# A change to a kernel

A Trainium2 kernel in raw Bass. Each change is traced through the code before it is run; then its result is given, and at the end why.

## The inputs

The reference program's inputs, by name, type and shape:

~~~text
x: float32 [128, 64, 256]
cond_1024: float32 [128, 256]
L0_cond_Wx: float32 [256, 256]
L0_cond_Wh: float32 [256, 256]
L0_cond_b: float32 [256]
L1_cond_weight: float32 [1, 256, 256, 1]
L2_cond_Wz: float32 [512, 256]
L2_cond_bz: float32 [256]
L2_cond_Wr: float32 [512, 256]
L2_cond_br: float32 [256]
L2_cond_Wh: float32 [512, 256]
L2_cond_bh: float32 [256]
L2_cond_Wp: float32 [256, 256]
L2_cond_bp: float32 [256]
L3_cond_w_W: float32 [512, 512]
L3_cond_w_b: float32 [512]
L3_cond_wx_W: float32 [256, 256]
L3_cond_wx_b: float32 [256]
L3_cond_wh_W: float32 [256, 256]
L3_cond_wh_b: float32 [256]
~~~

## The kernel

This version passes the check below. Parts that the changes do not touch are left out, as marked.

~~~python
import concourse.bass as bass
from concourse import mybir
from concourse.alu_op_type import AluOpType as ALU
from contextlib import ExitStack
F32 = mybir.dt.float32
F16 = mybir.dt.float16
I32 = mybir.dt.int32
ACT = mybir.ActivationFunctionType
AX = mybir.AxisListType.X
P = 128
D = 256
KC = D // P
UNROLL = 4
class Count:
    def __init__(self, eng, first):
        self.eng, self.first, self.known = eng, first, {}
    def __call__(self, k):
        if isinstance(self.first, int):
            return self.first + k
        if k not in self.known:
            self.known[k] = self.eng.snap(self.first + k)
        return self.known[k]
def build_kernel(nc, a, out):
    B, T, _ = a["x"].shape
    L = T * D // D
    assert B == P and T % UNROLL == 0 and a["x"].shape[2] == D
    GROUPS = T // UNROLL
    W_EXP, A_EXP = 14, 9
    H_SCALE = 2.0 ** 15
    CW = KC * D
    Z0, R0, C0, G0, P0, MX0, MH0, CHUNKS = 0, 2, 4, 6, 10, 11, 12, 14
    XMAX, HMAX = CHUNKS, CHUNKS + 1
    S0, SZ, SR, SC, SG, SP, SM, SA = range(8)
    NS = 8
    ctx = ExitStack()
    with ctx:
        def sb(name, shape, dt=F32):
            return ctx.enter_context(nc.sbuf_tensor(name, shape, dt))
        def sem(name):
            return ctx.enter_context(nc.semaphore(name))
        X = sb("X", [P, T * D])
        X_il = X[:, :].rearrange("p (i l) -> p i l", l=L)
        stage = sb("stage", [P, 2, D])
        xT = sb("xT", [P, 2, KC, B])
        ident = sb("ident", [P, P])
        ones = sb("ones", [P, D])
        warm = sb("warm", [P, 1])
        cond = sb("cond", [P, D])
        condT = sb("condT", [P, KC, B])
        condT2 = sb("condT2", [P, KC, B])
        wx0 = sb("wx0", [P, KC, D])
        wh0 = sb("wh0", [P, KC, D])
        b0 = sb("b0", [P, KC])
        wx0_s = sb("wx0_s", [P, KC, D])
        wh0_hi = sb("wh0_hi", [P, KC, D], F16)
# ... lines 56 to 60 left out
        h0T = sb("h0T", [P, 2, KC, B])
        h0_hi = sb("h0_hi", [P, KC, B], F16)
# ... lines 63 to 73 left out
        W = sb("W", [P, CHUNKS * CW])
# ... lines 75 to 126 left out
        banks = [ctx.enter_context(nc.psum_tensor(f"bank{i}", [P, 512], F32)) for i in range(8)]
        pre = banks[0:2]
        tin = banks[2:4]
# ... lines 130 to 134 left out
        def step_at(bank, j):
            return lambda f: bank[:, (2 * f + j % 2) * B:(2 * f + j % 2 + 1) * B]
        def pair_at(bank):
            return lambda f: bank[:, 2 * f * B:2 * (f + 1) * B]
        def alone_at(bank):
            return lambda f: bank[:, f * B:(f + 1) * B]
        def chunked(tile):
            return tile.rearrange("p (c b) -> p c b", b=B)
        x_loaded = sem("x_loaded")
        wx_loaded = sem("wx_loaded")
        cond_loaded = sem("cond_loaded")
        wh_loaded = sem("wh_loaded")
# ... lines 147 to 153 left out
        staged = sem("staged")
        x_transposed = sem("x_transposed")
        xT_ready = sem("xT_ready")
# ... lines 157 to 159 left out
        rnn_h = [sem(f"rnn_h{k}") for k in range(KC)]
        rnn_hi = [sem(f"rnn_hi{k}") for k in range(KC)]
        rnn_lo = [sem(f"rnn_lo{k}") for k in range(KC)]
        rnn_peaks = sem("rnn_peaks")
        rnn_peaks_shared = sem("rnn_peaks_shared")
        rnn_scale = sem("rnn_scale")
        rnn_w_ready = sem("rnn_w_ready")
# ... lines 167 to 230 left out
        def valid(t, off=0):
            return t is None or 0 <= t + off < T
        def split(t, off=0):
            return t is None or t + off >= UNROLL
        block = ctx.enter_context(nc.Block())
        @block.sync
        def _(sp):
            GC = UNROLL * D
            xv = a["x"].rearrange("b t d -> b (t d)")
            ov = out.rearrange("b t d -> b (t d)")
            sp.dma_start(X[:, 0:GC], xv[:, 0:GC]).then_inc(x_loaded, 16)
            sp.wait_ge(x_loaded, 16)
            sp.dma_start(X[:, GC:2 * GC], xv[:, GC:2 * GC]).then_inc(x_loaded, 16)
            for first, name, n in ((Z0, "L2_cond_Wz", 2), (R0, "L2_cond_Wr", 2), (C0, "L2_cond_Wh", 2),
                                   (G0, "L3_cond_w_W", 4), (P0, "L2_cond_Wp", 1), (MX0, "L3_cond_wx_W", 1),
                                   (MH0, "L3_cond_wh_W", 1)):
                src = a[name].rearrange("(c p) n -> p c n", p=P)
                sp.dma_start(W[:, first * CW:(first + n) * CW].rearrange("p (c n) -> p c n", n=src.shape[2]),
                             src).then_inc(weights_loaded, 16)
            for dst, name in ((bz, "L2_cond_bz"), (br, "L2_cond_br"), (bc, "L2_cond_bh"), (bp, "L2_cond_bp"),
                              (bg, "L3_cond_w_b"), (bx, "L3_cond_wx_b"), (bm, "L3_cond_wh_b")):
                sp.dma_start(dst[:, :], a[name].rearrange("(c p) -> p c", p=P),
                             allow_slow_non_contiguous=True).then_inc(weights_loaded, 16)
            with sp.Fori(2, GROUPS) as g:
                sp.wait_ge(x_loaded, g * 16)
                sp.dma_start(X[:, bass.ds(g * GC, GC)], xv[:, bass.ds(g * GC, GC)]).then_inc(x_loaded, 16)
            sp.wait_ge(x4_nat, UNROLL)
            sp.dma_start(ov[:, 0:GC], X[:, 0:GC]).then_inc(stored, 16)
            with sp.Fori(1, GROUPS) as g:
                sp.wait_ge(x4_nat, g * UNROLL + UNROLL)
                sp.dma_start(ov[:, bass.ds(g * GC, GC)], X[:, bass.ds(g * GC, GC)]).then_inc(stored, 16)
            sp.wait_ge(stored, 16 * GROUPS)
        @block.gpsimd
        def _(pool):
            pool.memset(ident[:, :], 0.0).then_inc(ident_zero, 1)
            pool.memset(W[:, (CHUNKS - 1) * CW:], 0.0).then_inc(pad_ready, 1)
            pool.memset(ones[:, :], 1.0).then_inc(ones_ready, 1)
            pool.wait_ge(ident_zero, 1)
            pool.affine_select(out=ident[:, :], in_=ident[:, :], compare_op=ALU.not_equal, fill=1.0,
                               base=0, pattern=[[-1, P]], channel_multiplier=1).then_inc(ident_ready, 1)
            def rnn(t, j, n, pos):
                if valid(t, 3):
                    s = (j + 3) % 2
                    if t is None or t + 3 >= 2:
                        pool.wait_ge(x_transposed, n(2))
                    if (j + 3) % UNROLL == 0:
                        if t is None:
                            pool.wait_ge(x_loaded, (pos + 3) * (16 // UNROLL) + 16)
                        else:
                            pool.wait_ge(x_loaded, 16 * ((t + 3) // UNROLL + 1))
                    pool.tensor_tensor(stage[:, s, :], X[:, bass.ds((pos + 3) * D, D)], ones[:, :],
                                       ALU.mult).then_inc(staged, 1)
            pool.wait_ge(ones_ready, 1)
            for t in range(-3, UNROLL):
                rnn(t, t % UNROLL, lambda k, t=t: t + k, t)
                if t == 1:
                    pool.wait_ge(condT_ready, 1)
                    pool.tensor_tensor(condT2[:, :, :], condT[:, :, :], condT[:, :, :], ALU.mult)
                    pool.wait_ge(w1T_ready, 1)
                    pool.tensor_tensor(w1T2[:, :, :], w1T[:, :, :], w1T[:, :, :], ALU.mult
                                       ).then_inc(squares_ready, 1)
                if t == 0:
                    pool.wait_ge(rnn_peaks, 1)
                    pool.partition_all_reduce(peak0_all[:, :], peak0[:, :], P, bass.bass_isa.ReduceOp.max
                                              ).then_inc(rnn_peaks_shared, 1)
            with pool.Fori(1, GROUPS - 1) as i:
                base = Count(pool, i * UNROLL)
                for j in range(UNROLL):
                    rnn(None, j, lambda k, j=j: base(j + k), i * UNROLL + j)
            def share_peaks(nth, first, end):
                pool.wait_ge(peaks_ready, nth)
                pool.partition_all_reduce(peak_all[:, first:end], peak[:, first:end], P,
                                          bass.bass_isa.ReduceOp.max).then_inc(peaks_shared, 1)
            rnn(T - UNROLL, 0, lambda k: T - UNROLL + k, T - UNROLL)
            share_peaks(1, 0, CHUNKS)
            def modulate(t, j, n, pos):
                if valid(t, 2):
                    if t is None or t >= 0:
                        pool.wait_ge(e_transposed, n(1))
                    pool.tensor_tensor(ey[:, j % 2, :], X_il[:, :, bass.ds(pos + 2, 1)], cond[:, :],
                                       ALU.mult).then_inc(ey_ready, 1)
# ... lines 312 to 320 left out
            for t in range(T - UNROLL, T):
                modulate(t, t % UNROLL, lambda k, t=t: t + k, t)
            def bring(pos, ahead, slot, freed):
                if freed is not None:
                    pool.wait_ge(x2_transposed, freed)
                pool.tensor_tensor(stage[:, slot % 2, :], X[:, bass.ds((pos + ahead) * D, D)], ones[:, :],
                                   ALU.mult).then_inc(staged2, 1)
            def gates(t, j, n, pos):
                if valid(t):
                    h = h2p[:, :] if j == 0 and (t is None or t > 0) else h2[:, (j + 1) % 2, :]
# ... lines 331 to 364 left out
        def _(act):
            act.dma_start(wx0[:, :, :], a["L0_cond_Wx"].rearrange("(c p) n -> p c n", p=P)).then_inc(wx_loaded, 16)
            act.dma_start(cond[:, :], a["cond_1024"]).then_inc(cond_loaded, 16)
            act.dma_start(wh0[:, :, :], a["L0_cond_Wh"].rearrange("(c p) n -> p c n", p=P)).then_inc(wh_loaded, 16)
            act.dma_start(b0[:, :], a["L0_cond_b"].rearrange("(c p) -> p c", p=P),
                          allow_slow_non_contiguous=True).then_inc(b0_loaded, 16)
            act.dma_start(w1[:, :, :], a["L1_cond_weight"].rearrange("e (c p) i f -> p c (e i f)", p=P)
                          ).then_inc(w1_loaded, 16)
            act.wait_ge(ones_ready, 1)
            nc.scalar.activation(warm[:, :], ones[:, 0:1], ACT.Sigmoid)
            def rnn(t, j, n, pos):
                if valid(t):
                    act.wait_ge(rnn_sum, n(1))
                    for f in range(KC):
                        nc.scalar.activation(h0T[:, j % 2, f, :], pre[j % 2][:, f * B:(f + 1) * B], ACT.Tanh,
                                             bias=b0[:, f:f + 1], scale=undo0[:, :] if split(t) else 1.0
                                             ).then_inc(rnn_h[f], 1)
                if split(t, 1) and valid(t, 1):
                    for f in range(KC):
                        act.wait_ge(rnn_h[f], n(1))
                        nc.scalar.activation(h0_hi[:, f, :], h0T[:, j % 2, f, :], ACT.Copy, scale=H_SCALE
                                             ).then_inc(rnn_hi[f], 1)
            act.wait_ge(b0_loaded, 16)
            for t in range(UNROLL):
                if t == UNROLL - 1:
                    act.wait_ge(rnn_scale, 1)
                    nc.scalar.activation(wx0_s[:, :, :], wx0[:, :, :], ACT.Copy, scale=scale0[:, :]
                                         ).then_inc(rnn_w_ready, 1)
                rnn(t, t % UNROLL, lambda k, t=t: t + k, t)
                if t == UNROLL - 3:
                    act.wait_ge(w1_transposed, 1)
                    nc.scalar.activation(w1T[:, :, :].rearrange("p c n -> p (c n)"), setup_ps[1][:, 0:CW], ACT.Copy
                                         ).then_inc(w1T_ready, 1)
                if t == UNROLL - 2:
                    act.wait_ge(rnn_scale, 1)
                    nc.scalar.activation(wh0_hi[:, :, :], wh0[:, :, :], ACT.Copy, scale=scale[:, S0:S0 + 1]
                                         ).then_inc(rnn_w_ready, 1)
            with act.Fori(1, GROUPS - 1) as i:
                base = Count(act, i * UNROLL)
                for j in range(UNROLL):
                    rnn(None, j, lambda k, j=j: base(j + k), i * UNROLL + j)
            for t in range(T - UNROLL, T):
                rnn(t, t % UNROLL, lambda k, t=t: t + k, t)
            def modulate(t, j, n, pos):
                if valid(t, 2):
                    act.wait_ge(e_transposed, n(3))
                    nc.scalar.activation(eyT[:, j % 2, :, :].rearrange("p c b -> p (c b)"),
                                         tin[j % 2][:, 0:KC * B], ACT.Copy).then_inc(eyT_ready, 1)
            for t in range(-2, UNROLL):
                modulate(t, t % UNROLL, lambda k, t=t: t + k, t)
            act.wait_ge(scales_ready, 1)
            act.wait_ge(weights_loaded, 16 * 14)
            with act.Fori(1, GROUPS - 1) as i:
                base = Count(act, i * UNROLL)
                done = act.snap(i)
                for j in range(UNROLL):
                    modulate(None, j, lambda k, j=j: base(j + k), i * UNROLL + j)
                    chunk = W[:, bass.ds(i * CW - CW, CW)]
                    if j == 0:
                        nc.scalar.activation(chunk, chunk, ACT.Copy,
                                             scale=chunk_scale[:, bass.ds(i - 1, 1)]).then_inc(w_scaled, 1)
                    if j == 2:
                        act.wait_ge(w_scaled, done)
# ... lines 428 to 432 left out
            def gate(dst, src, func, column, b, ready):
                for f in range(KC):
                    last = nc.scalar.activation(dst[:, f * B:(f + 1) * B], src(f), func,
                                                bias=b[:, f:f + 1], scale=undo_sum[:, column:column + 1])
                last.then_inc(ready, 1)
            def candidate(steps):
                act.wait_ge(mem_ready, steps)
                gate(mT, alone_at(mem), ACT.Tanh, SM, bx, m_ready)
            def gates(t, j, n, pos):
                if valid(t):
                    act.wait_ge(r_sum, n(1))
# ... lines 444 to 467 left out
                if valid(t) and j == UNROLL - 1 and (t is None or t < T - 1):
                    act.wait_ge(p_sum, (t + 1) // UNROLL if t is not None else known["nth"])
                    gate(pT, alone_at(P_ps), ACT.Tanh, SP, bp, p_ready)
                if j % 2 and valid(t, -2):
# ... lines 472 to 476 left out
                base = Count(act, i * UNROLL)
                known["nth"] = act.snap(i + 1)
                for j in range(UNROLL):
                    gates(None, j, lambda k, j=j: base(j + k), i * UNROLL + j)
            for t in range(T - UNROLL, T + 4):
                gates(t, t % UNROLL, lambda k, t=t: t + k, t)
        @block.vector
        def _(dve):
            def rnn(t, j, n, pos):
                if valid(t, 2):
                    dve.wait_ge(x_transposed, n(3))
                    nc.vector.tensor_copy(xT[:, j % 2, :, :].rearrange("p c b -> p (c b)"),
                                          tin[j % 2][:, 0:KC * B]).then_inc(xT_ready, 1)
                if split(t, 1) and valid(t, 1):
                    for f in range(KC):
                        dve.wait_ge(rnn_hi[f], n(-UNROLL + 2))
                        nc.vector.scalar_tensor_tensor(h0_lo[:, f, :], h0T[:, j % 2, f, :], H_SCALE,
                                                       h0_hi[:, f, :], ALU.mult, ALU.subtract
                                                       ).then_inc(rnn_lo[f], 1)
                if t == -2:
                    dve.wait_ge(cond_transposed, 1)
                    nc.vector.tensor_copy(condT[:, :, :].rearrange("p c b -> p (c b)"), setup_ps[0][:, 0:KC * B]
                                          ).then_inc(condT_ready, 1)
                if valid(t, -1):
                    dve.wait_ge(h_transposed, n(0))
                    x1 = X[:, bass.ds((pos - 1) * D, D)]
                    nc.vector.tensor_tensor(x1, tout[(j + 1) % 2][:, 0:D], x1, ALU.add).then_inc(x1_ready, 1)
                if valid(t, -2):
                    dve.wait_ge(x1_ready, n(-1))
                    nc.vector.tensor_reduce(xmax[:, bass.ds(pos - 2, 1)], X[:, bass.ds((pos - 2) * D, D)],
                                            AX, ALU.max, apply_absolute_value=True).then_inc(xmax_ready, 1)
            chain = [0]
            def link(ins):
                chain[0] += 1
                ins.then_inc(setup_step, 1)
                dve.wait_ge(setup_step, chain[0])
            def flat(tile):
                return tile[:, :, :].rearrange("p c n -> p (c n)")
            def first_guess():
                dve.wait_ge(norm_sum, 1)
                link(nc.vector.tensor_scalar(norm_v[:, :], setup_ps[0][:, 0:D], 1.0 / D, 1e-8, ALU.mult, ALU.add))
                link(nc.vector.tensor_scalar(norm_r[:, :].bitcast(I32), norm_v[:, :].bitcast(I32), -0.5,
                                             float(0x5F3759DF), ALU.mult, ALU.add))
            def refine():
                link(nc.vector.tensor_tensor(norm_q[:, :], norm_r[:, :], norm_r[:, :], ALU.mult))
                link(nc.vector.scalar_tensor_tensor(norm_q[:, :], norm_q[:, :], -0.5, norm_v[:, :],
                                                    ALU.mult, ALU.mult))
                link(nc.vector.scalar_tensor_tensor(norm_r[:, :], norm_q[:, :], 1.5, norm_r[:, :],
                                                    ALU.add, ALU.mult))
            def widest(column, first, count):
                return nc.vector.tensor_reduce(top[:, column:column + 1], peak_all[:, first:first + count], AX,
                                               ALU.max)
            def power_of_two(first, end, least, e):
                at = slice(first, end)
                link(nc.vector.tensor_scalar(top[:, at], top[:, at], least, None, ALU.max))
                link(nc.vector.tensor_scalar(power[:, at].bitcast(I32), top[:, at].bitcast(I32), 0x7F800000, None,
                                             ALU.bitwise_and))
                nc.vector.tensor_scalar(scale[:, at].bitcast(I32), power[:, at].bitcast(I32), -1.0,
                                        float((254 + e) << 23), ALU.mult, ALU.add)
                link(nc.vector.tensor_scalar(undo[:, at], power[:, at], 2.0 ** -e, None, ALU.mult))
            def weight_scales():
                dve.wait_ge(peaks_shared, 1)
                for column, first, count in ((SZ, Z0, 2), (SR, R0, 2), (SC, C0, 2), (SG, G0, 4), (SP, P0, 1)):
                    widest(column, first, count)
                link(widest(SM, MX0, 2))
                power_of_two(SZ, SA, 2.0 ** -100, W_EXP)
                for c0, count, column in ((Z0, 2, SZ), (R0, 2, SR), (C0, 2, SC), (G0, 4, SG), (P0, 1, SP),
                                          (MX0, 3, SM)):
                    last = nc.vector.tensor_copy(chunk_scale[:, c0:c0 + count],
                                                 scale[:, column:column + 1].to_broadcast([P, count]))
                last.then_inc(scales_ready, 1)
            def activation_scale():
                dve.wait_ge(peaks_shared, 2)
                link(widest(SA, XMAX, 2))
                power_of_two(SA, NS, 1.0, A_EXP)
                nc.vector.tensor_scalar(undo_sum[:, :], undo[:, :], undo[:, SA:SA + 1], None, ALU.mult)
                link(nc.vector.tensor_scalar(scale_m[:, :], scale[:, SM:SM + 1], scale[:, SA:SA + 1], None,
                                             ALU.mult))
                nc.vector.tensor_scalar(bm_s[:, :], bm[:, :], scale_m[:, :], None, ALU.mult).then_inc(scales_ready, 1)
            def rnn_weight_peak(nth, w, loaded):
                dve.wait_ge(loaded, 16)
                return nc.vector.tensor_reduce(peak0[:, nth:nth + 1], flat(w), AX, ALU.max,
                                               apply_absolute_value=True)
            def rnn_scales():
                dve.wait_ge(rnn_peaks_shared, 1)
                link(nc.vector.tensor_reduce(top[:, S0:S0 + 1], peak0_all[:, :], AX, ALU.max))
                power_of_two(S0, S0 + 1, 2.0 ** -60, W_EXP)
                nc.vector.tensor_scalar(undo0[:, :], undo[:, S0:S0 + 1], 1 / H_SCALE, None, ALU.mult)
                nc.vector.tensor_scalar(scale0[:, :], scale[:, S0:S0 + 1], H_SCALE, None, ALU.mult
                                        ).then_inc(rnn_scale, 1)
            for t in range(-2, UNROLL):
                rnn(t, t % UNROLL, lambda k, t=t: t + k, t)
                if t == -1:
                    rnn_weight_peak(0, wx0, wx_loaded)
                if t == 0:
                    rnn_weight_peak(1, wh0, wh_loaded).then_inc(rnn_peaks, 1)
                if t == 1:
                    rnn_scales()
                if t == 2:
                    dve.wait_ge(rnn_w_ready, 1)
                    nc.vector.scalar_tensor_tensor(flat(wh0_lo), flat(wh0), scale[:, S0:S0 + 1], flat(wh0_hi),
                                                   ALU.mult, ALU.subtract).then_inc(rnn_w_split, 1)
            first_guess()
            dve.wait_ge(weights_loaded, 16 * 14)
            dve.wait_ge(pad_ready, 1)
            with dve.Fori(1, GROUPS - 1) as i:
                base = Count(dve, i * UNROLL)
                for j in range(UNROLL):
                    rnn(None, j, lambda k, j=j: base(j + k), i * UNROLL + j)
# ... lines 586 to 597 left out
            link(nc.vector.tensor_scalar(gain[:, :], norm_r[:, :], float(D) ** -0.5, None, ALU.mult))
            def modulate(t, j, n, pos):
                if valid(t):
                    dve.wait_ge(mod_sum, n(1))
                    if t is None or t >= 2:
                        dve.wait_ge(x2_nat, n(-1))
                    nc.vector.tensor_tensor(mod[:, j % 2, :], mod_ps[j % 2][:, 0:D], gain[:, :], ALU.mult
                                            ).then_inc(mod_ready, 1)
                if valid(t, -1):
                    dve.wait_ge(mod_ready, n(0))
                    x2 = X_il[:, :, bass.ds(pos - 1, 1)]
                    nc.vector.tensor_tensor(x2, mod[:, (j + 1) % 2, :], x2, ALU.add).then_inc(x2_nat, 1)
# ... lines 610 to 612 left out
            with dve.Fori(1, GROUPS - 1) as i:
# ... lines 614 to 618 left out
                nc.vector.tensor_tensor(W_lo[:, bass.ds(i * CW - CW, CW)], W[:, bass.ds(i * CW - CW, CW)],
                                        W_hi[:, bass.ds(i * CW - CW, CW)], ALU.subtract).then_inc(w_lo_ready, 1)
            for t in range(T - UNROLL, T + 1):
                modulate(t, t % UNROLL, lambda k, t=t: t + k, t)
# ... lines 623 to 631 left out
            def reset_state(t, j, n):
                if valid(t):
                    h = h2p[:, :] if j == 0 and (t is None or t > 0) else h2[:, (j + 1) % 2, :]
                    dve.wait_ge(r_ready, n(1))
                    nc.vector.tensor_tensor(rh[:, :], rT[:, :], h, ALU.mult).then_inc(rh_ready, 1)
            def reset_state_hi(t, n):
                if valid(t):
                    dve.wait_ge(rh_ready, n(1))
                    nc.vector.tensor_copy(rh_hi[:, :], rh[:, :]).then_inc(rh_hi_ready, 1)
            def reset_state_lo(t, n):
                if valid(t):
                    dve.wait_ge(rh_hi_ready, n(1))
                    nc.vector.tensor_tensor(rh_lo[:, :], rh[:, :], rh_hi[:, :], ALU.subtract
                                            ).then_inc(rh_split, 1)
            def input_hi(t, j, n, off):
                if valid(t, off):
                    dve.wait_ge(x2T_ready, n(off + 1))
                    if t is None or t >= 0:
                        dve.wait_ge(r_sum, n(1))
                    nc.vector.tensor_copy(x2_hi[:, :, off % 2, :], chunked(x2T[:, (j + off) % UNROLL, :])
                                          ).then_inc(x2_hi_ready, 1)
            def input_lo(t, j, n, off):
                if valid(t, off):
                    dve.wait_ge(x2_hi_ready, n(off + 1))
                    nc.vector.tensor_tensor(x2_lo[:, :, off % 2, :], chunked(x2T[:, (j + off) % UNROLL, :]),
                                            x2_hi[:, :, off % 2, :], ALU.subtract).then_inc(x2_split, 1)
            def new_part(t, n):
                if valid(t, -3):
                    dve.wait_ge(m_ready, n(-2))
                    dve.wait_ge(oh_ready, n(-2))
                    nc.vector.scalar_tensor_tensor(om[:, :], mT[:, :], scale[:, SA:SA + 1], one_o[:, :],
                                                   ALU.mult, ALU.mult).then_inc(om_ready, 1)
            def state(t, j, n):
                if valid(t, -3):
                    dve.wait_ge(om_ready, n(-2))
                    nc.vector.tensor_tensor(h3[:, (j + 1) % 2, :], om[:, :], oh[:, :], ALU.add
                                            ).then_inc(h3_ready, 1)
            def state_hi(t, j, n):
                if valid(t, -3):
                    dve.wait_ge(h3_ready, n(-2))
                    nc.vector.tensor_copy(h3_hi[:, :], h3[:, (j + 1) % 2, :]).then_inc(h3_hi_ready, 1)
            def state_lo(t, j, n):
                if valid(t, -3):
                    dve.wait_ge(h3_hi_ready, n(-1))
                    nc.vector.tensor_tensor(h3_lo[:, :], h3[:, (j + 1) % 2, :], h3_hi[:, :], ALU.subtract
                                            ).then_inc(h3_split, 1)
            def gates(t, j, n, pos):
# ... lines 679 to 696 left out
                if valid(t):
# ... lines 698 to 703 left out
                    if t is None or t < T - 1:
# ... lines 705 to 707 left out
                        nc.vector.tensor_tensor(h2_lo[:, :], h2[:, j % 2, :], h2_hi[:, :], ALU.subtract
                                                ).then_inc(h2_split_p if j == UNROLL - 1 else h2_next, 1)
                if valid(t):
                    dve.wait_ge(x3_ready, n(1))
                    nc.vector.tensor_copy(x3_hi[:, j // 2, :, j % 2, :], chunked(x3T[:, j, :])).then_inc(x3_hi_ready, 1)
                if valid(t, -2):
                    dve.wait_ge(mem_sum, n(-1))
                    dve.wait_ge(hid_ready, n(-1))
                    for f in range(KC):
                        at = slice(f * B, (f + 1) * B)
                        last = nc.vector.scalar_tensor_tensor(mem_h[:, at], M_ps[:, KC * B + f * B:KC * B + (f + 1) * B],
                                                              bm_s[:, f:f + 1], hidT[:, at], ALU.add, ALU.mult)
                    last.then_inc(mem_h_ready, 1)
                    dve.wait_ge(mem_h_ready, n(-1))
                    nc.vector.tensor_tensor(mem[:, :], M_ps[:, 0:KC * B], mem_h[:, :], ALU.add
# ... lines 723 to 726 left out
                if valid(t) and j == UNROLL - 1 and (t is None or t < T - 1):
                    dve.wait_ge(p_ready, nth(t, pos))
                    nc.vector.tensor_scalar(h2_hi[:, :], pT[:, :], scale[:, SA:SA + 1], None, ALU.mult
                                            ).then_inc(h2_hi_ready, 1)
                    nc.vector.tensor_scalar(h2p[:, :], pT[:, :], scale[:, SA:SA + 1], None, ALU.mult)
                    dve.wait_ge(h2_hi_ready, pairs(t, j, pos, 1))
                    nc.vector.scalar_tensor_tensor(h2_lo[:, :], pT[:, :], scale[:, SA:SA + 1], h2_hi[:, :],
                                                   ALU.mult, ALU.subtract).then_inc(h2_next, 1)
            known = {}
            def nth(t, pos):
                return (t + 1) // UNROLL if t is not None else known["nth"]
            def pairs(t, j, pos, more=0):
                if t is not None:
                    return t // UNROLL * (UNROLL + 1) + j + 1 + more
                if j + more not in known:
                    known[j + more] = dve.snap(known["i"] * (UNROLL + 1) + (j + more + 1))
                return known[j + more]
# ... lines 744 to 755 left out
        def _(pe):
            def mm(dst, lhsT, rhs, start=False):
                return nc.tensor.matmul(dst, lhsT, rhs, start=start, stop=True, skip_group_check=True)
            def transposed(dst, src):
                for c in range(KC):
                    last = nc.tensor.transpose(dst[:, c * P:(c + 1) * P], src[:, c * P:(c + 1) * P], ident[:, :])
                return last
            def keep_warm(count, bank):
                for _ in range(count):
                    nc.tensor.transpose(bank[:, 0:P], ident[:, :], ident[:, :])
            def rnn(t, j, n, pos):
                if valid(t) and split(t):
                    for k in range(KC):
                        pe.wait_ge(rnn_hi[k], n(-UNROLL + 1))
                        for f in range(KC):
                            for w in (wh0_hi, wh0_lo):
                                mm(pre[j % 2][:, f * B:(f + 1) * B], w[:, k, f * P:(f + 1) * P], h0_hi[:, k, :])
                    for k in range(KC):
                        pe.wait_ge(rnn_lo[k], n(-UNROLL + 1))
                        for f in range(KC):
                            last = mm(pre[j % 2][:, f * B:(f + 1) * B], wh0_hi[:, k, f * P:(f + 1) * P],
                                      h0_lo[:, k, :])
                    last.then_inc(rnn_sum, 1)
                elif valid(t):
                    for k in range(KC):
                        if t == 0:
                            pe.wait_ge(condT_ready, 1)
                            pe.wait_ge(wh_loaded, 16)
                            h = condT[:, k, :]
                        else:
                            pe.wait_ge(rnn_h[k], n(0))
                            h = h0T[:, (j + 1) % 2, k, :]
                        for f in range(KC):
                            last = mm(pre[j % 2][:, f * B:(f + 1) * B], wh0[:, k, f * P:(f + 1) * P], h)
                    last.then_inc(rnn_sum, 1)
                if valid(t, 2):
                    pe.wait_ge(staged, n(3))
                    if t is None or t >= 0:
                        pe.wait_ge(xT_ready, n(1))
                    transposed(tin[j % 2], stage[:, j % 2, :]).then_inc(x_transposed, 1)
                if valid(t, 1):
                    if t == -1:
                        pe.wait_ge(wx_loaded, 16)
                    if t == UNROLL - 1:
                        pe.wait_ge(rnn_w_ready, 2)
                    pe.wait_ge(xT_ready, n(2))
                    wx = wx0_s if split(t, 1) else wx0
                    for k in range(KC):
                        for f in range(KC):
                            mm(pre[(j + 1) % 2][:, f * B:(f + 1) * B], wx[:, k, f * P:(f + 1) * P],
                               xT[:, (j + 1) % 2, k, :], start=(k == 0 and f == 0))
                if t == -2:
                    pe.wait_ge(cond_loaded, 16)
                    transposed(setup_ps[0], cond).then_inc(cond_transposed, 1)
                if valid(t, -1):
                    if t == T:
                        for k in range(KC):
                            pe.wait_ge(rnn_h[k], T)
                    if t is None or t >= 3:
                        pe.wait_ge(x1_ready, n(-2))
                    transposed(tout[(j + 1) % 2], h0T[:, (j + 1) % 2, :, :].rearrange("p c b -> p (c b)")
                               ).then_inc(h_transposed, 1)
            pe.wait_ge(ident_ready, 1)
            keep_warm(12, setup_ps[0])
            for t in range(-2, UNROLL):
                rnn(t, t % UNROLL, lambda k, t=t: t + k, t)
                if t == 1:
                    pe.wait_ge(w1_loaded, 16)
                    for c in range(KC):
                        for o in range(KC):
                            last = nc.tensor.transpose(setup_ps[1][:, c * D + o * P:c * D + (o + 1) * P],
                                                       w1[:, o, c * P:(c + 1) * P], ident[:, :])
                    last.then_inc(w1_transposed, 1)
            pe.wait_ge(rnn_w_split, 1)
            pe.wait_ge(squares_ready, 1)
            for k in range(KC):
                last = mm(setup_ps[0][:, 0:D], condT2[:, k, :], w1T2[:, k, :], start=(k == 0))
            last.then_inc(norm_sum, 1)
            with pe.Fori(1, GROUPS - 1) as i:
                base = Count(pe, i * UNROLL)
# ... lines 836 to 839 left out
            keep_warm(24, setup_ps[0])
            def modulate(t, j, n, pos):
                if valid(t):
                    pe.wait_ge(eyT_ready, n(1))
                    if t is None or t >= 2:
                        pe.wait_ge(mod_ready, n(-1))
                    for k in range(KC):
                        last = mm(mod_ps[j % 2][:, 0:D], eyT[:, j % 2, k, :], w1T[:, k, :], start=(k == 0))
                    last.then_inc(mod_sum, 1)
                if valid(t, 2):
                    pe.wait_ge(ey_ready, n(3))
                    if t is None or t >= 0:
                        pe.wait_ge(eyT_ready, n(1))
                    transposed(tin[j % 2], ey[:, j % 2, :]).then_inc(e_transposed, 1)
            for t in range(-2, UNROLL):
                modulate(t, t % UNROLL, lambda k, t=t: t + k, t)
# ... lines 856 to 861 left out
            def flat(tile):
                return lambda k: tile[:, k, :, :].rearrange("p s b -> p (s b)")
            def product(dst, w_at, x_hi, x_lo, begins=False):
                for k in range(KC):
                    for f in range(KC):
                        c = w_at(k, f)
                        for w, x in ((W_hi, x_hi), (W_hi, x_lo), (W_lo, x_hi)):
                            last = mm(dst(f), w[:, c:c + P], x(k), begins)
                            begins = False
                return last
            def high_part(dst, w_at, x_hi):
                for k in range(KC):
                    for f in range(KC):
                        for w in (W_hi, W_lo):
                            mm(dst(f), w[:, w_at(k, f):w_at(k, f) + P], x_hi(k))
            def low_part(dst, w_at, x_lo):
                for k in range(KC):
                    for f in range(KC):
                        last = mm(dst(f), W_hi[:, w_at(k, f):w_at(k, f) + P], x_lo(k))
                return last
            def block_at(chunk):
                return lambda k, f: chunk * CW + k * D + f * P
            def fused_at(half, part):
                return lambda k, f: (G0 + 2 * half + k) * CW + part * D + f * P
            h2_pair = alone_at(h2_hi), alone_at(h2_lo)
            h3_pair = alone_at(h3_hi), alone_at(h3_lo)
            def memory_of_x(t, j, n):
                pair, step = (j + 2) // 2 % 2, j % 2
                pe.wait_ge(x3_split, n(-1))
                if t is None or t >= 3:
                    pe.wait_ge(mem_ready, n(-2))
                product(alone_at(M_ps), block_at(MX0), lambda k: x3_hi[:, pair, k, step, :],
                        lambda k: x3_lo[:, pair, k, step, :], True)
            def fused_of_x(t, j, n, bank, part, used):
                pair = (j + 2) // 2 % 2
                pe.wait_ge(x3_split, n(0))
                if t is None or t >= 4:
                    pe.wait_ge(used, n(-2))
                product(pair_at(bank), fused_at(0, part), flat(x3_hi[:, pair, :, :, :]),
                        flat(x3_lo[:, pair, :, :, :]), True)
            def recurrent_of_x(t, n, bank, chunk, used):
                if t is None or t >= 0:
                    pe.wait_ge(used, n(1))
                product(pair_at(bank), block_at(chunk), flat(x2_hi), flat(x2_lo), True)
# ... lines 906 to 956 left out
            def nth(t, j):
                return (t + 1) // UNROLL if t is not None else known["nth" if j else "before"]
# ... lines 959 to 972 left out
_INS = ["x", "cond_1024", "L0_cond_Wx", "L0_cond_Wh", "L0_cond_b", "L1_cond_weight", "L2_cond_Wz", "L2_cond_bz",
        "L2_cond_Wr", "L2_cond_br", "L2_cond_Wh", "L2_cond_bh", "L2_cond_Wp", "L2_cond_bp", "L3_cond_w_W",
        "L3_cond_w_b", "L3_cond_wx_W", "L3_cond_wx_b", "L3_cond_wh_W", "L3_cond_wh_b"]
def kernel(**inputs):
# ... lines 977 to 981 left out
    for name in _INS:
        arr = np.ascontiguousarray(inputs[name])
        arrays[f"in_{name}"] = arr
        aps[name] = nc.dram_tensor(f"in_{name}", arr.shape, mybir.dt.from_np(arr.dtype), kind="ExternalInput").ap()
    out = nc.dram_tensor("out_x", arrays["in_x"].shape, F32, kind="ExternalOutput").ap()
# ... lines 987 to 990 left out
~~~

## The check

Each version is built for the chip and then run in the instruction-level simulator with its race detector on. The run must end, and the outputs must be finite and agree with the reference within bounds. A version can fail by a data race, a semaphore race, a deadlock, NaN or inf, wrong values, a read of memory that it has not written, or a refusal by the build. The simulator fills memory that was never written with NaN and refuses most reads of bytes that still belong to an earlier tile. The race detector takes semaphore waits and drains, with what follows from them, as order. Queue order serves between TensorE's matmuls and transposes, except in the row-tile case below; on another engine it does not order a compute instruction's write after an earlier compute instruction's read, whatever the distance. It also counts as data races, when nothing orders them, two engines on one PSUM bank and 32-partition quadrant, reads included; two matmuls from different row tiles of one tiling mode into one bank and quadrant; and two Pool instructions in which different Q7 cores both read or both write the same 16 partitions, the cores being counted from each operand's start partition. A wait on an engine's compute instruction covers its earlier compute instructions. Most reads of SBUF or PSUM bytes last written under another tensor's name are refused, padding included.

## Change 1, to the kernel above

~~~diff
--- before.py
+++ after.py
@@ -41,7 +41,7 @@
         X = sb("X", [P, T * D])
         X_il = X[:, :].rearrange("p (i l) -> p i l", l=L)
         stage = sb("stage", [P, 2, D])
-        xT = sb("xT", [P, 2, KC, B])
+        xT = sb("xT", [P, 2, KC, 2, B])
         ident = sb("ident", [P, P])
         ones = sb("ones", [P, D])
         warm = sb("warm", [P, 1])
@@ -269,19 +269,18 @@
             pool.affine_select(out=ident[:, :], in_=ident[:, :], compare_op=ALU.not_equal, fill=1.0,
                                base=0, pattern=[[-1, P]], channel_multiplier=1).then_inc(ident_ready, 1)
             def rnn(t, j, n, pos):
-                if valid(t, 3):
-                    s = (j + 3) % 2
-                    if t is None or t + 3 >= 2:
-                        pool.wait_ge(x_transposed, n(2))
-                    if (j + 3) % UNROLL == 0:
+                if valid(t, 4):
+                    if t is None or t + 4 >= 2:
+                        pool.wait_ge(x_transposed, n(3))
+                    if j == 0:
                         if t is None:
-                            pool.wait_ge(x_loaded, (pos + 3) * (16 // UNROLL) + 16)
+                            pool.wait_ge(x_loaded, (pos + 4) * (16 // UNROLL) + 16)
                         else:
-                            pool.wait_ge(x_loaded, 16 * ((t + 3) // UNROLL + 1))
-                    pool.tensor_tensor(stage[:, s, :], X[:, bass.ds((pos + 3) * D, D)], ones[:, :],
+                            pool.wait_ge(x_loaded, 16 * ((t + 4) // UNROLL + 1))
+                    pool.tensor_tensor(stage[:, j % 2, :], X[:, bass.ds((pos + 4) * D, D)], ones[:, :],
                                        ALU.mult).then_inc(staged, 1)
             pool.wait_ge(ones_ready, 1)
-            for t in range(-3, UNROLL):
+            for t in range(-4, UNROLL):
                 rnn(t, t % UNROLL, lambda k, t=t: t + k, t)
                 if t == 1:
                     pool.wait_ge(condT_ready, 1)
@@ -289,7 +288,7 @@
                     pool.wait_ge(w1T_ready, 1)
                     pool.tensor_tensor(w1T2[:, :, :], w1T[:, :, :], w1T[:, :, :], ALU.mult
                                        ).then_inc(squares_ready, 1)
-                if t == 0:
+                if t == -1:
                     pool.wait_ge(rnn_peaks, 1)
                     pool.partition_all_reduce(peak0_all[:, :], peak0[:, :], P, bass.bass_isa.ReduceOp.max
                                               ).then_inc(rnn_peaks_shared, 1)
@@ -376,7 +375,7 @@
                 if valid(t):
                     act.wait_ge(rnn_sum, n(1))
                     for f in range(KC):
-                        nc.scalar.activation(h0T[:, j % 2, f, :], pre[j % 2][:, f * B:(f + 1) * B], ACT.Tanh,
+                        nc.scalar.activation(h0T[:, j % 2, f, :], step_at(pre[j // 2], j)(f), ACT.Tanh,
                                              bias=b0[:, f:f + 1], scale=undo0[:, :] if split(t) else 1.0
                                              ).then_inc(rnn_h[f], 1)
                 if split(t, 1) and valid(t, 1):
@@ -386,17 +385,16 @@
                                              ).then_inc(rnn_hi[f], 1)
             act.wait_ge(b0_loaded, 16)
             for t in range(UNROLL):
-                if t == UNROLL - 1:
+                rnn(t, t % UNROLL, lambda k, t=t: t + k, t)
+                if t == 0:
                     act.wait_ge(rnn_scale, 1)
                     nc.scalar.activation(wx0_s[:, :, :], wx0[:, :, :], ACT.Copy, scale=scale0[:, :]
                                          ).then_inc(rnn_w_ready, 1)
-                rnn(t, t % UNROLL, lambda k, t=t: t + k, t)
                 if t == UNROLL - 3:
                     act.wait_ge(w1_transposed, 1)
                     nc.scalar.activation(w1T[:, :, :].rearrange("p c n -> p (c n)"), setup_ps[1][:, 0:CW], ACT.Copy
                                          ).then_inc(w1T_ready, 1)
                 if t == UNROLL - 2:
-                    act.wait_ge(rnn_scale, 1)
                     nc.scalar.activation(wh0_hi[:, :, :], wh0[:, :, :], ACT.Copy, scale=scale[:, S0:S0 + 1]
                                          ).then_inc(rnn_w_ready, 1)
             with act.Fori(1, GROUPS - 1) as i:
@@ -483,17 +481,17 @@
         @block.vector
         def _(dve):
             def rnn(t, j, n, pos):
-                if valid(t, 2):
-                    dve.wait_ge(x_transposed, n(3))
-                    nc.vector.tensor_copy(xT[:, j % 2, :, :].rearrange("p c b -> p (c b)"),
-                                          tin[j % 2][:, 0:KC * B]).then_inc(xT_ready, 1)
+                if valid(t, 4):
+                    dve.wait_ge(x_transposed, n(5))
+                    nc.vector.tensor_copy(xT[:, j // 2, :, j % 2, :], chunked(tin[j % 2][:, 0:KC * B])
+                                          ).then_inc(xT_ready, 1)
                 if split(t, 1) and valid(t, 1):
                     for f in range(KC):
                         dve.wait_ge(rnn_hi[f], n(-UNROLL + 2))
                         nc.vector.scalar_tensor_tensor(h0_lo[:, f, :], h0T[:, j % 2, f, :], H_SCALE,
                                                        h0_hi[:, f, :], ALU.mult, ALU.subtract
                                                        ).then_inc(rnn_lo[f], 1)
-                if t == -2:
+                if t == -3:
                     dve.wait_ge(cond_transposed, 1)
                     nc.vector.tensor_copy(condT[:, :, :].rearrange("p c b -> p (c b)"), setup_ps[0][:, 0:KC * B]
                                           ).then_inc(condT_ready, 1)
@@ -564,16 +562,15 @@
                 nc.vector.tensor_scalar(undo0[:, :], undo[:, S0:S0 + 1], 1 / H_SCALE, None, ALU.mult)
                 nc.vector.tensor_scalar(scale0[:, :], scale[:, S0:S0 + 1], H_SCALE, None, ALU.mult
                                         ).then_inc(rnn_scale, 1)
-            for t in range(-2, UNROLL):
+            for t in range(-4, UNROLL):
                 rnn(t, t % UNROLL, lambda k, t=t: t + k, t)
+                if t == -3:
+                    rnn_weight_peak(0, wx0, wx_loaded)
+                    rnn_weight_peak(1, wh0, wh_loaded).then_inc(rnn_peaks, 1)
                 if t == -1:
-                    rnn_weight_peak(0, wx0, wx_loaded)
-                if t == 0:
-                    rnn_weight_peak(1, wh0, wh_loaded).then_inc(rnn_peaks, 1)
-                if t == 1:
                     rnn_scales()
                 if t == 2:
-                    dve.wait_ge(rnn_w_ready, 1)
+                    dve.wait_ge(rnn_w_ready, 2)
                     nc.vector.scalar_tensor_tensor(flat(wh0_lo), flat(wh0), scale[:, S0:S0 + 1], flat(wh0_hi),
                                                    ALU.mult, ALU.subtract).then_inc(rnn_w_split, 1)
             first_guess()
@@ -764,16 +761,17 @@
                 for _ in range(count):
                     nc.tensor.transpose(bank[:, 0:P], ident[:, :], ident[:, :])
             def rnn(t, j, n, pos):
+                sums = step_at(pre[j // 2], j)
                 if valid(t) and split(t):
                     for k in range(KC):
                         pe.wait_ge(rnn_hi[k], n(-UNROLL + 1))
                         for f in range(KC):
                             for w in (wh0_hi, wh0_lo):
-                                mm(pre[j % 2][:, f * B:(f + 1) * B], w[:, k, f * P:(f + 1) * P], h0_hi[:, k, :])
+                                mm(sums(f), w[:, k, f * P:(f + 1) * P], h0_hi[:, k, :])
                     for k in range(KC):
                         pe.wait_ge(rnn_lo[k], n(-UNROLL + 1))
                         for f in range(KC):
-                            last = mm(pre[j % 2][:, f * B:(f + 1) * B], wh0_hi[:, k, f * P:(f + 1) * P],
+                            last = mm(sums(f), wh0_hi[:, k, f * P:(f + 1) * P],
                                       h0_lo[:, k, :])
                     last.then_inc(rnn_sum, 1)
                 elif valid(t):
@@ -784,27 +782,30 @@
                             h = condT[:, k, :]
                         else:
                             pe.wait_ge(rnn_h[k], n(0))
+                            if j % 2 == 1:
+                                pe.wait_ge(rnn_h[1], n(0))
                             h = h0T[:, (j + 1) % 2, k, :]
                         for f in range(KC):
-                            last = mm(pre[j % 2][:, f * B:(f + 1) * B], wh0[:, k, f * P:(f + 1) * P], h)
+                            last = mm(sums(f), wh0[:, k, f * P:(f + 1) * P], h)
                     last.then_inc(rnn_sum, 1)
-                if valid(t, 2):
-                    pe.wait_ge(staged, n(3))
-                    if t is None or t >= 0:
-                        pe.wait_ge(xT_ready, n(1))
+                if valid(t, 4):
+                    pe.wait_ge(staged, n(5))
+                    if t is None or t >= -2:
+                        pe.wait_ge(xT_ready, n(3))
                     transposed(tin[j % 2], stage[:, j % 2, :]).then_inc(x_transposed, 1)
-                if valid(t, 1):
-                    if t == -1:
+                f, ahead = j % 2, 2 - j % 2
+                if valid(t, ahead) and (t is None or t >= -2):
+                    if t == -2:
                         pe.wait_ge(wx_loaded, 16)
-                    if t == UNROLL - 1:
-                        pe.wait_ge(rnn_w_ready, 2)
-                    pe.wait_ge(xT_ready, n(2))
-                    wx = wx0_s if split(t, 1) else wx0
+                    if t == UNROLL - 2:
+                        pe.wait_ge(rnn_w_ready, 1)
+                    pe.wait_ge(xT_ready, n(ahead + 2))
+                    wx = wx0_s if split(t, ahead) else wx0
                     for k in range(KC):
-                        for f in range(KC):
-                            mm(pre[(j + 1) % 2][:, f * B:(f + 1) * B], wx[:, k, f * P:(f + 1) * P],
-                               xT[:, (j + 1) % 2, k, :], start=(k == 0 and f == 0))
-                if t == -2:
+                        mm(pair_at(pre[(j // 2 + 1) % 2])(f), wx[:, k, f * P:(f + 1) * P],
+                           xT[:, (j // 2 + 1) % 2, k, :, :].rearrange("p s b -> p (s b)"),
+                           start=(k == 0 and f == 0))
+                if t == -3:
                     pe.wait_ge(cond_loaded, 16)
                     transposed(setup_ps[0], cond).then_inc(cond_transposed, 1)
                 if valid(t, -1):
@@ -817,7 +818,7 @@
                                ).then_inc(h_transposed, 1)
             pe.wait_ge(ident_ready, 1)
             keep_warm(12, setup_ps[0])
-            for t in range(-2, UNROLL):
+            for t in range(-4, UNROLL):
                 rnn(t, t % UNROLL, lambda k, t=t: t + k, t)
                 if t == 1:
                     pe.wait_ge(w1_loaded, 16)
~~~

### Trace

1. The hunks in order.
 - `xT` gains a step axis: [P, 2, KC, 2, B], 4 KiB per partition, up from 2.
 - Pool `rnn` stages step t+4 into `stage[j % 2]`, starting at t=-4. The peak reduce moves from t=0 to t=-1.
 - ACT's tanh reads `step_at(pre[j // 2], j)`.
 - ACT makes `wx0_s` after step 0 and `wh0_hi` after step 2, without its second `rnn_scale` wait.
 - DVE copies step t+4 into `xT[:, j // 2, :, j % 2, :]`. condT moves to -3, both weight peaks to -3, the scales to -1, and the split waits for `rnn_w_ready` 2.
 - PE recurrence uses `sums`, with an added `rnn_h[1]` wait on odd unsplit steps.
 - PE transposes step t+4. The x product handles a pair of steps, one half f per iteration, in `pre[(j // 2 + 1) % 2]`. The cond transpose moves to -3.

2. Shapes and space. `pair_at` gives 256 fp32 columns, at 0:256 or 256:512, inside one 512-column bank. `step_at` with f=1 and odd j ends at 512. The moving operand `xT[:, s, k, :, :]` is 256 contiguous columns, legal for the matmul. The DVE copy has [P, 2, 128] on both sides, with PSUM as its only source and SBUF as destination. Growth is 2 KiB, and the total cannot be formed.

3. Staging on Pool. Step t+4 has the parity of j. At t=-4 and -3 there is no `x_transposed` wait, and slots 0 and 1 are fresh. At t=-2 the wait is n(3)=1, the transpose of step 0 out of slot 0. For loads, t=-4 waits 16 and t=0 waits 32. In the loop, pos=4i gives 16i+32, which is 16(i+2) and covers group i+1. The last loop trip, t=T-5, stages step T-1, and the later call at T-4 is invalid. Every slot and load is matched.

4. tin and transposes. PE at t waits `staged` t+5, exactly step t+4. `xT_ready` n(3)=t+3 says that step t+2, the former holder of `tin[j % 2]`, has been copied. At t=-2 that is 1, the copy of step 0. DVE waits `x_transposed` t+5. PE and DVE therefore alternate on each tin bank.

5. xT reuse. PE at even t reads the pair t+2, t+3 after `xT_ready` n(4)=t+4. At odd t it reads t+1, t+2 after n(3)=t+3. Values: t=-2 waits 2, t=-1 waits 2, t=0 waits 4, t=2 waits 6. Could DVE overwrite a pair while the odd half reads it? PE at t=1 reads slot 1 (steps 2, 3). DVE at t=2 writes step 6 into slot 1 after `x_transposed` 7, incremented by PE in iteration 2, after the products of iteration 1. The wait covers those earlier matmuls. DVE at t=3 writes the other half after 8, which is later still.

6. Accumulation bits. The only start is at k=0, f=0, on an even iteration. By the Trainium skill's PSUM page it clears the whole bank's bits in the written quadrants. Columns 0:256 are then written and summed over k. The next iteration's f=1, k=0 finds clear bits at 256:512 and overwrites; k=1 adds. Recurrence for both steps comes later and adds. Is a live step cleared? PE at t=2 starts `pre[0]`, whose steps 0 and 1 are finished; steps 2 and 3 live in `pre[1]`. At t=4 it starts `pre[1]`, after step 3. No partial sum is lost.

7. Bank conflicts between PE and ACT. Steps 2m and 2m+1 now share a bank.
 - Step 1 writes `pre[0]` while ACT may be reading step 0's f=1 there. The added `rnn_h[1]` wait, n(0)=1, comes before the first matmul of k=0. Step 3 does the same with 3.
 - In the split path, step 5 waits `rnn_hi[0]` for 2. ACT increments it in iteration 4, after both tanh instructions in its queue, so the wait covers the f=1 read.
 - The x product at t=2 writes `pre[0]`. PE has already waited `rnn_h[1]` at 2, after step 1's tanh. At t=4, `rnn_hi` at 1 covers step 3's read of `pre[1]`. At odd t the target's readers are older still.
 - While ACT reads step t, PE's x product writes the other bank, and the next step in the same bank is gated as above.

8. Scaled weights. The t=2 product is for steps 4 and 5: `split(2, 2)` is true, so it uses `wx0_s` after `rnn_w_ready` 1, now the increment of `wx0_s`. Iteration 3 has `split(3, 1)` true, the same weights. Iterations 0 and 1 use `wx0` for steps 2 and 3, and ACT applies `undo0` only from t=4. `wh0_hi` is read by DVE after `rnn_w_ready` 2. PE waits `rnn_w_split` before step 4, which covers both halves. The removed `rnn_scale` wait is replaced by the one at t=0 on the same engine, and `scale` is unchanged since.

9. Startup cycle check. DVE at -3 needs `x_transposed` 2, the cond transpose and two loads, then raises `rnn_peaks`. Pool at -1 stages step 3 after `x_transposed` 2, then reduces. DVE at -1 needs `x_transposed` 4. That needs PE at -2 to pass `xT_ready` 2 (DVE at -3) and `wx_loaded`. The scales then follow `rnn_peaks_shared`. ACT needs `rnn_scale` only after step 0, and nothing on that path needs ACT compute. Pool at t=1 waits `w1T_ready` after staging step 5, so PE at 1 can reach w1. DVE at 2 waits `rnn_w_ready` 2, which ACT gives after `rnn_sum` 3 from PE at 2. PE at 2 needs `xT_ready` 6, from DVE at 1. No cycle.

10. Steady state and tail. PE at t needs DVE's copy from t-1 at most, while DVE at t needs PE's transpose from t. `rnn_lo` at t-3 comes from DVE at t-1. At T-4 and later no staging or transpose is valid. At T-2 `valid(t, 2)` fails and at T-1 `valid(t, 1)` fails, so all pairs end at T-1. At t=T only the h transpose remains, after `rnn_h` at T.

11. Moved setup reads. `peak0` has both columns written before `rnn_peaks`. `condT` is written at -3, and PE's `condT_ready` wait at 0 precedes its later writes of `setup_ps[0]`. ACT reads `wx0` after `rnn_scale`, which follows DVE's `wx_loaded` wait. The tail calls and loop bodies in 586–597 and 836–839 are left out. The extra distinct counts (DVE's reach j+5) add about one register value per loop, and the builder's register limit is not printed.

12. The riskiest new access is step t's recurrent write beside ACT's read of step t-1 in the same bank. It is closed by `pe.wait_ge(rnn_h[1], n(0))` on unsplit steps and by `pe.wait_ge(rnn_hi[k], n(-UNROLL + 1))` on split ones. Second is the xT pair overwrite, closed by `dve.wait_ge(x_transposed, n(5))`. No fault appears in the printed lines, so the forecast is a pass, with small doubt for the unseen lines.

Verdict before the run: it passes the check (chance of passing: 87 in 100).

### Result

The version passed the check.

## Why change 1 passed

A near version failed with a data race:

~~~text
PsumBankConflict: PSUM bank conflict (core 0): PE WRITE(bank0) and the earlier Activation READ(bank0) both use PSUM bank 0, partitions 0-31, and nothing orders them: the earlier instruction is Activation instruction #8 and engine PE is only synchronized with Activation instructions through #7.
Prior Instruction I-516 : ACT Activation out=[dt.float32@h0T_set+128:[[512, 128], [1, 128]]] in=[dt.float32@bank0_set+256:[[512, 128], [1, 128]], dt.float32@b0_set+1:[[2, 128], [1, 1]], 1, 0] func=ActivationFunctionType.Tanh  update:S[rnn_h1]++1
[cut]
~~~

From that version to this one:

~~~diff
--- before.py
+++ after.py
@@ -783,4 +783,6 @@
                         else:
                             pe.wait_ge(rnn_h[k], n(0))
+                            if j % 2 == 1:
+                                pe.wait_ge(rnn_h[1], n(0))
                             h = h0T[:, (j + 1) % 2, k, :]
                         for f in range(KC):
~~~

The change puts steps 2m and 2m+1 into one PSUM bank: `step_at(pre[j // 2], j)` replaces `pre[j % 2]`. PE's first matmul of an odd unsplit step can then meet ACT's tanh of the step before it in that bank.

For step 1, `pe.wait_ge(rnn_h[k], n(0))` with k=0 orders PE only after the f=0 tanh. The added `pe.wait_ge(rnn_h[1], n(0))` under `if j % 2 == 1` also orders it after the f=1 tanh, before any matmul of the step.

The near version lacks exactly those two lines. Its message names an ACT Tanh reading `bank0_set+256`, writing `h0T_set+128` and updating `rnn_h1`: f=1 of an even step. PE is synchronized "only" through Activation #7. The message does not print the PE instruction. It is likely a k=0 matmul of step 1.

The old layout protected the same single wait, because step 1 went to the other bank. On split steps, `rnn_hi[0]` is raised by an ACT instruction queued after both tanh, so the wait on it covers them.

The deciding rule is stated by the check and its message: two engines on one bank and 32-partition quadrant must be ordered, reads included. The Trainium skill's page on PSUM says that the chip raises `PSUM_COLLISION` when two engines access one bank and quadrant at the same time. The near version on a chip: not run.

The trace in hindsight. Step 7 decided it: the added wait, n(0)=1 at step 1 and 3 at step 3, comes before the first k=0 matmul, and step 5's `rnn_hi[0]` count of 2 comes from ACT iteration 4, after both tanh. The near version's message confirms the first part.

Recounts of step 3 (16i+32), step 5 (`x_transposed` 7) and step 8 (`split(2, 2)` true) agree with the code.

The pass settles step 11's doubts about the omitted lines 586–597 and 836–839 and about the register limit, and also the space total that step 2 could not form, all for the build and the simulator only.

To carry over. When a change packs consecutive steps into one PSUM bank, check that the next step's first matmul waits for every read of the previous step in that bank, including the half whose data that matmul does not use.
